# A change to a kernel

A Trainium2 kernel in Tile. Each change is traced through the code before it is run; then its result is given, and at the end why.

## The inputs

The reference program's inputs, by name, type and shape:

~~~text
x: float32 [2, 256, 256]
ctx_1024: float32 [2, 4096, 256]
mask_1x1xSxS2_if1: int32 [1, 1, 256, 4096]
mask_SxS2_ff0: float32 [256, 4096]
L0_xattn_Wq: float32 [256, 256]
L0_xattn_bq: float32 [256]
L0_xattn_Wk: float32 [256, 256]
L0_xattn_bk: float32 [256]
L0_xattn_Wv: float32 [256, 256]
L0_xattn_bv: float32 [256]
L0_xattn_Wo: float32 [256, 256]
L0_xattn_bo: float32 [256]
L0_attn_norm_w: float32 [256]
L0_attn_in_w: float32 [1024, 256]
L0_attn_in_b: float32 [1024]
L0_attn_dwa_k: float32 [512, 1, 4]
L0_attn_dwa_b: float32 [512]
L0_attn_A: float32 [512, 16]
L0_attn_Bm: float32 [16, 512]
L0_attn_sym_k: float32 [512, 1, 9]
L0_attn_sym_b: float32 [512]
L0_attn_pw_w: float32 [512, 512]
L0_attn_pw_b: float32 [512]
L0_attn_ha_w: float32 [256, 512]
L0_attn_ha_b: float32 [256]
L0_attn_hb_w: float32 [256, 512]
L0_attn_hb_b: float32 [256]
L0_attn_fuse_w: float32 [512, 512]
L0_attn_fuse_b: float32 [512]
L0_attn_out_w: float32 [256, 512]
L0_attn_out_b: float32 [256]
L0_ffn_ln1_g: float32 [256]
L0_ffn_ln1_b: float32 [256]
L0_ffn_w1: float32 [1024, 256]
L0_ffn_b1: float32 [1024]
L0_ffn_ln2_g: float32 [1024]
L0_ffn_ln2_b: float32 [1024]
L0_ffn_w2: float32 [256, 1024]
L0_ffn_b2: float32 [256]
L1_xattn_Wq: float32 [256, 256]
L1_xattn_bq: float32 [256]
L1_xattn_Wk: float32 [256, 256]
L1_xattn_bk: float32 [256]
L1_xattn_Wv: float32 [256, 256]
L1_xattn_bv: float32 [256]
L1_attn_Wq: float32 [256, 1024]
L1_attn_Wk: float32 [256, 1024]
L1_attn_Wv: float32 [256, 1024]
L1_attn_Wo: float32 [1024, 256]
L1_ffn_expert_embeddings: float32 [8, 256]
L1_ffn_first_linear: float32 [8, 512, 256]
L1_ffn_second_linear: float32 [8, 256, 512]
~~~

## The kernel

This version passes the check below. Parts that the changes do not touch are left out, as marked.

~~~python
from contextlib import ExitStack
import numpy as np
import concourse.bass as bass
import concourse.tile as tile
from concourse import mybir
from concourse.masks import make_identity
from concourse._compat import with_exitstack
F32 = mybir.dt.float32
BF16 = mybir.dt.bfloat16
I32 = mybir.dt.int32
AF = mybir.ActivationFunctionType
ALU = mybir.AluOpType
AX = mybir.AxisListType
P = 128
B = 2
S = 256
NTOK = B * S
NT = NTOK // P
D = 256
S2 = 4096
NKC = S2 // P
BIG = 3.0e38
# ... lines 23 to 26 left out
def interleave(*gens):
    live = list(gens)
    while live:
        for g in list(live):
            try:
                next(g)
            except StopIteration:
                live.remove(g)
class Kernel:
    def __init__(self, tc, T, out, ctx):
        self.tc, self.nc, self.T, self.out, self.ctx = tc, tc.nc, T, out, ctx
        nc = self.nc
        self.pers = ctx.enter_context(tc.tile_pool(name="pers", bufs=1))
        self.sm = ctx.enter_context(tc.tile_pool(name="sm", bufs=4))
        pers = self.pers
        self.x = pers.tile([P, NT, D], F32, name="x")
        self.xn = pers.tile([P, NT, D], F32, name="xn")
        self.xnT = pers.tile([P, 2, NTOK], F32, name="xnT")
# ... lines 45 to 47 left out
        self.ident = pers.tile([P, P], F32, name="ident")
        make_identity(nc, self.ident)
        self.identb = pers.tile([P, P], BF16, name="identb")
        nc.vector.tensor_copy(self.identb, self.ident)
# ... lines 52 to 56 left out
    def open_psum(self, ones, twos, accs=0):
        es = ExitStack()
        self.ps1, self.ps2, self.ps3 = (
            es.enter_context(self.tc.tile_pool(name=f"{n}{ones}", bufs=k, space=bass.MemoryType.PSUM)) if k else None
            for n, k in (("ps1", ones), ("ps2", twos), ("ps3", accs))
        )
        return es
    def bank(self, name):
        return self.ps1.tile([P, 512], F32, name=name, tag="ps1")
    def bank2(self, name):
        return self.ps2.tile([P, 2, 512], F32, name=name, tag="ps2")
    def evac(self, out, in_):
        self.flip ^= 1
        if self.flip:
            self.nc.vector.tensor_copy(out, in_)
        else:
            self.nc.scalar.copy(out, in_)
    def bcast_load(self, dst, src):
        n = src.shape[0]
        self.nc.sync.dma_start(dst, src.rearrange("(o n) -> o n", o=1).to_broadcast([P, n]))
    def rstd(self, out, var, eps):
        nc = self.nc
        n = var.shape[1]
        ve = self.sm.tile([P, NT], F32, name="ve", tag="ve")
        nc.vector.tensor_scalar(ve[:, :n], var, eps, None, ALU.add)
        nc.gpsimd.tensor_tensor(out, ve[:, :n], self.nhalf[:, :n], ALU.pow)
    def layernorm(self, dst, src, eps=1e-5):
        nc = self.nc
        mv = self.sm.tile([P, NT, 2], F32, name="mv", tag="mv")
        for t in range(NT):
            st = self.sm.tile([P, 6], F32, name="bst", tag="bst")
            nc.vector.bn_stats(st, src[:, t, :])
            nc.vector.bn_aggr(mv[:, t, :], st)
        rs = self.sm.tile([P, NT], F32, name="rs", tag="rs")
        self.rstd(rs, mv[:, :, 1], eps)
        for t in range(NT):
            nc.vector.tensor_scalar(
                dst[:, t, :], src[:, t, :], mv[:, t, 0:1], rs[:, t : t + 1], ALU.subtract, ALU.mult
            )
    def to_T(self, dst, src, scale=None):
        nc = self.nc
        for c in range(2):
            ps = self.bank("psT")
            for t in range(NT):
                nc.tensor.transpose(ps[:, t * P : (t + 1) * P], src[:, t, c * P : (c + 1) * P], self.ident)
            if scale is None:
                self.evac(dst[:, c, :], ps)
            else:
                nc.vector.tensor_scalar(dst[:, c, :], ps, scale[:, c : c + 1], None, ALU.mult)
    def project_T(self, w, m, rhs, nk, emit, width=NTOK):
        for i in range(m):
            ps = self.bank("psP")
            for k in range(nk):
                self.nc.tensor.matmul(ps[:, :width], lhsT=w(k, i), rhs=rhs[:, k, :], start=k == 0, stop=k == nk - 1)
            emit(i, ps[:, :width])
# ... lines 112 to 130 stand in the diff
        nc.sync.dma_start(wo, T["x0_wo"])
        bo = a1.tile([P, D], F32, name="bo")
# ... lines 133 to 301 stand in the diff
    def slot(self, name, shape):
        n = int(np.prod(shape))
        assert n <= 1024
        t = self.ring.tile([P, 1024], F32, name=name, tag="w")[:, :n]
        if len(shape) == 2:
            t = t.rearrange("p (a b) -> p a b", a=shape[0])
        elif len(shape) == 3:
            t = t.rearrange("p (a b c) -> p a b c", a=shape[0], b=shape[1])
        return t
    def load(self, src):
        t = self.slot("w", src.shape[1:])
        self.nc.sync.dma_start(t, src)
        return t
    def load_rows(self, src):
        t = self.slot("w", src.shape)
        self.bcast_load(t, src)
        return t
    def l0_attn(self):
        nc, T, tc = self.nc, self.T, self.tc
        es = ExitStack()
        b1 = es.enter_context(tc.tile_pool(name="b1", bufs=1))
# ... lines 323 to 340 left out
        self.layernorm(self.xn, self.x)
        h = b1.tile([P, NT, D], F32, name="h")
        mv = self.sm.tile([P, NT, 2], F32, name="mv", tag="mv")
        ms = self.sm.tile([P, NT], F32, name="ms", tag="ms")
        for t in range(NT):
            st = self.sm.tile([P, 6], F32, name="bst", tag="bst")
            nc.vector.bn_stats(st, self.xn[:, t, :])
            nc.vector.bn_aggr(mv[:, t, :], st)
        nc.vector.tensor_tensor(ms, mv[:, :, 0], mv[:, :, 0], ALU.mult)
        nc.vector.tensor_tensor(ms, ms, mv[:, :, 1], ALU.add)
        rs = self.sm.tile([P, NT], F32, name="rs", tag="rs")
        self.rstd(rs, ms, 1e-6)
        for t in range(NT):
            nc.vector.tensor_scalar(h[:, t, :], self.xn[:, t, :], rs[:, t : t + 1], None, ALU.mult)
        hT = b1.tile([P, 2, NTOK], F32, name="hT")
        self.to_T(hT, h, scale=nw)
        PAD = 4
        val = b1.tile([P, 4, B, S + 2 * PAD], F32, name="val")
        nc.gpsimd.memset(val[:, :, :, 0:PAD], 0.0)
        nc.gpsimd.memset(val[:, :, :, PAD + S :], 0.0)
        gate = b1.tile([P, 4, NTOK], F32, name="gate")
        def in_out(i, ps):
            if i < 4:
                nc.scalar.activation(
                    val[:, i, :, PAD : PAD + S], ps.rearrange("p (b s) -> p b s", b=B), AF.Identity,
                    bias=in_b[:, 4 + i : 5 + i],
                )
            else:
                nc.scalar.activation(gate[:, i - 4, :], ps, AF.Sigmoid, bias=in_b[:, i - 4 : i - 3])
        self.project_T(lambda k, i: w_in[k][:, ((i + 4) % 8) * P : ((i + 4) % 8 + 1) * P], 8, hT, 2, in_out)
        def conv(name, taps, n, bias, off):
            y = b1.tile([P, 4, B, S], F32, name=name)
            for c in range(4):
                nc.vector.tensor_scalar(
                    y[:, c], val[:, c, :, off : off + S], taps[:, c, 0:1], bias[:, c : c + 1], ALU.mult, ALU.add
                )
                for k in range(1, n):
                    nc.vector.scalar_tensor_tensor(
                        y[:, c], val[:, c, :, off + k : off + k + S], taps[:, c, k : k + 1], y[:, c],
                        ALU.mult, ALU.add,
# ... lines 381 to 384 left out
        ps = self.bank("psA")
# ... lines 386 to 388 left out
        nc.scalar.copy(a16[:, 0, :], ps[:16, :])
        a2 = b1.tile([P, 4, NTOK], F32, name="a2t")
        self.project_T(lambda k, i: bm[:, i * P : (i + 1) * P], 4, a16, 1, lambda i, ps: self.evac(a2[:, i, :], ps))
        cat = b1.tile([P, 4, NTOK], F32, name="cat")
        def ha_out(i, ps):
            nc.scalar.activation(cat[:, i, :], ps, AF.Identity, bias=ha_b[:, i : i + 1])
        self.project_T(lambda k, i: w_ha[:, k, i * P : (i + 1) * P], 2, a2, 4, ha_out)
        sg = b1.tile([P, 4, NTOK], F32, name="sg")
        for c in range(4):
            nc.scalar.activation(sg[:, c, :], yb[:, c, :], AF.Sigmoid)
            nc.vector.tensor_tensor(sg[:, c, :], sg[:, c, :], yb[:, c, :], ALU.mult)
        pw = b1.tile([P, 4, NTOK], F32, name="pw")
        def pw_out(i, ps):
            nc.scalar.activation(pw[:, i, :], ps, AF.Identity, bias=pw_b[:, i : i + 1])
        self.project_T(lambda k, i: w_pw[k // 2][:, k % 2, i * P : (i + 1) * P], 4, sg, 4, pw_out)
        def hb_out(i, ps):
            nc.scalar.activation(cat[:, 2 + i, :], ps, AF.Identity, bias=hb_b[:, i : i + 1])
        self.project_T(lambda k, i: w_hb[:, k, i * P : (i + 1) * P], 2, pw, 4, hb_out)
        y = b1.tile([P, 4, NTOK], F32, name="y")
        def fuse_out(i, ps):
            nc.vector.scalar_tensor_tensor(y[:, i, :], ps, fuse_b[:, i : i + 1], gate[:, i, :], ALU.add, ALU.mult)
        self.project_T(lambda k, i: w_fu[k // 2][:, k % 2, i * P : (i + 1) * P], 4, cat, 4, fuse_out)
        for t in range(NT):
            ps = self.bank("psO")[:, :D]
# ... lines 413 to 416 left out
            tmp = self.sm.tile([P, D], F32, name="tmp", tag="tmp", bufs=2)
            nc.vector.tensor_tensor(tmp, self.xn[:, t, :], out_b, ALU.add)
# ... lines 419 to 421 left out
    def quantize_weight(self, pool, w, n, name):
        nc = self.nc
        tot = self.sm.tile([P, len(w)], F32, name="tot", tag="tot")
        for i, t in enumerate(w):
            nc.vector.tensor_reduce(
                tot[:, i : i + 1], t, AX.X if len(t.shape) == 2 else AX.XY, ALU.add, apply_absolute_value=True
            )
        ps = self.bank("psW")
# ... lines 430 to 434 left out
        nc.vector.tensor_scalar(mean, ps[:, 0:1], 1.0 / n, 1e-5, ALU.mult, ALU.max)
        sc = self.sm.tile([P, 1], F32, name="wsc", tag="wsc")
        nc.vector.reciprocal(sc, mean)
        outs = []
        for i, t in enumerate(w):
            q = pool.tile([P] + list(t.shape[1:]), BF16, name=f"q_{name}_{i}")
            nc.vector.tensor_scalar(t, t, sc, 1.0, ALU.mult, ALU.min)
            nc.vector.tensor_scalar(t, t, -1.0, ROUND, ALU.max, ALU.add)
            nc.vector.tensor_scalar(q, t, -ROUND, None, ALU.add)
            outs.append(q)
        return outs, mean
    def quantize_act(self, q, h, mean, fac):
        nc = self.nc
        am = self.sm.tile([P, 1], F32, name="am", tag="am")
        nc.vector.tensor_reduce(am, h, AX.X, ALU.max, apply_absolute_value=True)
        nc.vector.tensor_scalar(am, am, 1e-5, None, ALU.max)
        sc = self.sm.tile([P, 1], F32, name="asc", tag="asc")
        nc.vector.reciprocal(sc, am)
        nc.vector.tensor_scalar(sc, sc, 127.0, None, ALU.mult)
        nc.vector.tensor_scalar(fac, am, mean, 1.0 / 127.0, ALU.mult, ALU.mult)
        nc.vector.tensor_scalar(h, h, sc, 127.0, ALU.mult, ALU.min)
        nc.vector.tensor_scalar(h, h, -128.0, ROUND, ALU.max, ALU.add)
        nc.vector.tensor_scalar(q, h, -ROUND, None, ALU.add)
    def l0_ffn(self):
        nc, T, tc = self.nc, self.T, self.tc
        H = 1024
        es = ExitStack()
        f1 = es.enter_context(tc.tile_pool(name="f1", bufs=1))
        f2 = es.enter_context(tc.tile_pool(name="f2", bufs=2))
# ... lines 464 to 472 left out
        (q1, m1) = self.quantize_weight(f1, w1, D * H, "w1")
        self.layernorm(self.xn, self.x)
        hn = f1.tile([P, NT, D], F32, name="hn")
        self.layernorm(hn, self.xn)
        def first(t):
            h = hn[:, t, :]
            nc.vector.tensor_tensor(h, h, g1, ALU.mult)
            nc.vector.tensor_tensor(h, h, be1, ALU.add)
            qa = f2.tile([P, D], BF16, name="qa", tag="qa")
            fac = self.sm.tile([P, 1], F32, name="fac", tag="fac")
            self.quantize_act(qa, h, m1, fac)
            psT = self.ps1.tile([P, 2, P], BF16, name="psTb", tag="ps1")
            for k in range(2):
                nc.tensor.transpose(psT[:, k, :], qa[:, k * P : (k + 1) * P], self.identb)
            qT = f2.tile([P, 2, P], BF16, name="qTb", tag="qTb")
            nc.scalar.copy(qT, psT)
            ps = self.bank2("psH")
# ... lines 490 to 494 left out
            h2 = f2.tile([P, H], F32, name="h2", tag="h2", bufs=4)
            nc.vector.scalar_tensor_tensor(h2, ps.rearrange("p a b -> p (a b)"), fac, b1, ALU.mult, ALU.add)
            nc.scalar.activation(h2, h2, AF.Gelu)
            return h2
        def second(t, h2):
            st = self.sm.tile([P, 2, 6], F32, name="bst2", tag="bst2")
            for n in range(2):
                nc.vector.bn_stats(st[:, n, :], h2[:, n * 512 : (n + 1) * 512])
            mv = self.sm.tile([P, 2], F32, name="mv2", tag="mv2")
            nc.vector.bn_aggr(mv, st)
# ... lines 505 to 528 left out
    def l1_xattn(self):
        nc, T, tc = self.nc, self.T, self.tc
        es = ExitStack()
        c1 = es.enter_context(tc.tile_pool(name="c1", bufs=1))
        c2 = es.enter_context(tc.tile_pool(name="c2", bufs=2))
# ... lines 534 to 538 left out
        bv = c1.tile([P, D], F32, name="bv1")
# ... lines 540 to 551 left out
        ps = self.bank("psB")
# ... lines 553 to 563 left out
        def scores(t, ctxT, mask, res):
            sc = c2.tile([P, S2], F32, name="sc", tag="sc")
            for kb in range(8):
                ps = self.bank2("psS1")[:, 0, :]
                for k in range(2):
                    nc.tensor.matmul(
                        ps, lhsT=qk[:, k, t * P : (t + 1) * P], rhs=ctxT[kb][:, k, :], start=k == 0, stop=k == 1
                    )
                nc.vector.scalar_tensor_tensor(
                    sc[:, kb * 512 : (kb + 1) * 512], ps, sb[:, t : t + 1],
                    mask[kb // 2][:, (kb % 2) * 512 : (kb % 2 + 1) * 512], ALU.add, ALU.add,
                )
                yield
            nm = self.sm.tile([P, 1], F32, name="nm1", tag="nm1")
            nc.vector.tensor_reduce(nm, sc, AX.X, ALU.max, negate=True)
            su = self.sm.tile([P, 1], F32, name="su1", tag="su1")
            nc.scalar.activation(sc, sc, AF.Exp, bias=nm, accum_out=su)
            rc = self.sm.tile([P, 1], F32, name="rc1", tag="rc1")
            nc.vector.reciprocal(rc, su)
            res.append((sc, rc))
        def weigh(t, sc, rc, cn):
            av = self.bank("av1")[:, :D]
            def add(i, pT):
                for c in range(4):
                    nc.tensor.matmul(
                        av, lhsT=pT[:, c, :], rhs=cn[i][:, c, :], start=i + c == 0, stop=i == 7 and c == 3
                    )
            before = None
            for i in range(8):
                ps = self.bank2("psT1")[:, 0, :]
                for c in range(4):
                    nc.tensor.transpose(
                        ps[:, c * P : (c + 1) * P], sc[:, (4 * i + c) * P : (4 * i + c + 1) * P], self.ident
                    )
                pT = c2.tile([P, 4, P], F32, name="pT", tag="pT", bufs=3)
                self.evac(pT.rearrange("p a b -> p (a b)"), ps)
                if before is not None:
                    add(*before)
                before = (i, pT)
                yield
            add(*before)
            u = c2.tile([P, D], F32, name="u", tag="u")
            nc.vector.tensor_scalar(u, av, rc, None, ALU.mult)
            ps = self.bank2("psU")[:, 0, 0:D]
            for k in range(2):
                nc.tensor.transpose(ps[:, k * P : (k + 1) * P], u[:, k * P : (k + 1) * P], self.ident)
            uT = c2.tile([P, 2, P], F32, name="uT", tag="uT")
            nc.vector.tensor_copy(uT.rearrange("p a b -> p (a b)"), ps)
            ps = self.bank2("psO1")[:, 0, 0:D]
            for k in range(2):
                nc.tensor.matmul(ps, lhsT=uT[:, k, :], rhs=wv[:, k, :], start=k == 0, stop=k == 1)
            nc.vector.tensor_tensor(self.x[:, t, :], self.x[:, t, :], bv, ALU.add)
            nc.vector.tensor_tensor(self.x[:, t, :], self.x[:, t, :], ps, ALU.add)
        masks, res, last = [], [], []
        for b in range(B):
            ctxT = [self.load(T["ctxT"][b, :, :, kb * 512 : (kb + 1) * 512]) for kb in range(8)]
# ... lines 620 to 630 left out
    def l1_attn(self):
        nc, T, tc = self.nc, self.T, self.tc
# ... lines 633 to 643 left out
            r = d1.tile([P, 8, NTOK], F32, name=n + "T")
# ... lines 645 to 664 left out
        d2 = es.enter_context(tc.tile_pool(name="d2", bufs=2))
# ... lines 666 to 676 left out
        qT, kT = rT["q"], rT["k"]
        def softmax(b, hg):
            causal = hg < 2
            probs = []
            for qc in range(2):
                nk = P * (qc + 1) if causal else S
                st = self.bank2("psS2").rearrange("p a (h k) -> p (a h) k", h=2)
# ... lines 684 to 697 left out
                nm = self.sm.tile([P, 4], F32, name="nm4", tag="nm4")
# ... lines 699 to 705 left out
                rc = self.sm.tile([P, 4], F32, name="rc4", tag="rc4")
                nc.vector.reciprocal(rc, su)
                nc.vector.tensor_tensor(
                    p[:, :, :nk], p[:, :, :nk], rc.unsqueeze(2).to_broadcast([P, 4, nk]), ALU.mult
                )
                probs.append(p)
            return probs
        def weigh(b, hg, probs):
            causal = hg < 2
            blocks = [(0, 0), (0, 1), (1, 1)] if causal else [(0, 0), (0, 1), (1, 0), (1, 1)]
            nb = len(blocks) * P
            ot = self.bank("ot").rearrange("p (h s) -> p h s", h=2)
            for par in range(2):
                psT = self.bank2("psT2")
                for hh in range(2):
                    for n, (kc, qc) in enumerate(blocks):
                        nc.tensor.transpose(
                            psT[:, hh, n * P : (n + 1) * P],
                            probs[qc][:, 2 * par + hh, kc * P : (kc + 1) * P], self.ident,
                        )
                pT = d2.tile([P, 2, 512], F32, name="pT2", tag="pT2", bufs=2)
                self.evac(pT[:, :, :nb], psT[:, :, :nb])
                for hh in range(2):
                    h = 4 * hg + 2 * hh + par
                    for kc in range(2):
                        q0 = P if causal and kc == 1 else 0
                        nc.tensor.matmul(
                            ot[64 * par : 64 * par + 64, hh, q0:],
                            lhsT=v[:, 2 * b + kc, 64 * h : 64 * h + 64],
                            rhs=pT[:, hh, kc * S : kc * S + S - q0],
                            start=kc == 0, stop=kc == 1,
                        )
            self.evac(oT[:, 2 * hg : 2 * hg + 2, b * S : (b + 1) * S], ot)
        groups = [(b, hg) for b in range(B) for hg in range(4)]
        before = None
        for gr in [*groups, None]:
            probs = softmax(*gr) if gr else None
            if before:
                weigh(*before)
            before = gr and (*gr, probs)
        for t in range(NT):
            ps = self.bank2("psO2")[:, 0, 0:D]
# ... lines 748 to 753 left out
    def l1_ffn(self):
        nc, T, tc = self.nc, self.T, self.tc
        E, CAP = 8, 64
        cst = self.cst
        es = ExitStack()
        e1 = es.enter_context(tc.tile_pool(name="e1", bufs=1))
        e2 = es.enter_context(tc.tile_pool(name="e2", bufs=2))
# ... lines 761 to 764 left out
        self.layernorm(self.xn, self.x)
        self.to_T(self.xnT, self.xn)
        ps = self.bank("psD").rearrange("p (t e) -> p t e", e=E)
        for t in range(NT):
            for k in range(2):
                nc.tensor.matmul(
                    ps[:, t, :], lhsT=self.xnT[:, k, t * P : (t + 1) * P], rhs=emb[:, k, :], start=k == 0, stop=k == 1
# ... lines 772 to 775 left out
        before = cst[:, C_LT : C_LT + E * E].rearrange("p (a b) -> p a b", a=E)
        for t in range(NT):
            row = dot[:, t, :].unsqueeze(1).to_broadcast([P, E, E])
            col = dot[:, t, :].unsqueeze(2).to_broadcast([P, E, E])
            gt = e2.tile([P, E, E], F32, name="gt", tag="gt")
            eq = e2.tile([P, E, E], F32, name="eq", tag="eq")
            nc.vector.tensor_tensor(gt, row, col, ALU.is_gt)
            nc.vector.tensor_tensor(eq, row, col, ALU.is_equal)
            nc.vector.tensor_tensor(eq, eq, before, ALU.mult)
            nc.vector.tensor_tensor(gt, gt, eq, ALU.add)
            nc.vector.tensor_reduce(rank[:, t, :], gt, AX.X, ALU.add)
        sel = e1.tile([P, NT, E], F32, name="selx")
        nc.vector.tensor_scalar(sel, rank, 1.5, None, ALU.is_lt)
        mx = e1.tile([P, NT], F32, name="mxd")
        nc.vector.tensor_reduce(mx, dot, AX.X, ALU.max)
        wt = e1.tile([P, NT, E], F32, name="wt")
        nc.vector.tensor_tensor(wt, dot, mx.unsqueeze(2).to_broadcast([P, NT, E]), ALU.subtract)
        nc.scalar.activation(wt, wt, AF.Exp)
        nc.vector.tensor_tensor(wt, wt, sel, ALU.mult)
        su = e1.tile([P, NT], F32, name="sud")
        nc.vector.tensor_reduce(su, wt, AX.X, ALU.add)
        nc.vector.reciprocal(su, su)
        nc.vector.tensor_tensor(wt, wt, su.unsqueeze(2).to_broadcast([P, NT, E]), ALU.mult)
        one = e1.tile([P, NT, E], F32, name="one")
        nc.vector.tensor_scalar(one, wt, 0.0, None, ALU.is_gt)
        ps = self.bank("psC").rearrange("p (t e) -> p t e", e=E)
# ... lines 802 to 808 left out
        nc.vector.tensor_tensor(place, ps[:, 0:NT, :], one, ALU.mult)
# ... lines 810 to 813 left out
        for t in range(NT):
            nc.vector.tensor_tensor(
                pick[:, t], cst[:, C_IOTA : C_IOTA + CAP].unsqueeze(1).to_broadcast([P, E, CAP]),
                place[:, t, :].unsqueeze(2).to_broadcast([P, E, CAP]), ALU.is_equal,
            )
            wp = e1.tile([P, E, CAP], F32, name=f"wp{t}")
            nc.vector.tensor_tensor(
                wp, pick[:, t], wt[:, t, :].unsqueeze(2).to_broadcast([P, E, CAP]), ALU.mult
            )
            wps.append(wp)
        gT = e1.tile([P, 2, E * CAP], F32, name="gT")
        for c in range(2):
            ps = self.bank("psG")
            for t in range(NT):
                nc.tensor.matmul(
                    ps, lhsT=self.xn[:, t, c * P : (c + 1) * P], rhs=pick[:, t].rearrange("p e s -> p (e s)"),
                    start=t == 0, stop=t == NT - 1,
                )
            self.evac(gT[:, c, :], ps)
        for pr in range(E // 2):
            ps = self.bank("psW")
            for t in range(NT):
                nc.tensor.transpose(
                    ps[:, t * P : (t + 1) * P], wps[t][:, 2 * pr : 2 * pr + 2, :].rearrange("p e s -> p (e s)"),
                    self.ident,
                )
            self.evac(wpT[:, pr, :], ps)
        ex = e1.tile([P, E // 2, D], F32, name="ex")
        for pr in range(E // 2):
            po = self.bank("psE")[:, 0:D]
            for i in range(2):
                e = 2 * pr + i
                ps = self.bank2("psI")[:, 0, 0 : 4 * CAP].rearrange("p (c s) -> p c s", c=4)
# ... lines 847 to 858 left out
            self.evac(ex[:, pr, :], po)
        out = self.out.rearrange("b (t p) d -> p (b t) d", p=P)
        for t in range(NT):
            ps = self.bank("psF")[:, 0:D]
# ... lines 863 to 870 left out
def tile_perceiver(ctx: ExitStack, tc: tile.TileContext, T, out):
    k = Kernel(tc, T, out, ctx)
    with k.open_psum(3, 2, 1):
        k.l0_xattn()
    ctx.enter_context(k.open_psum(2, 3))
# ... lines 876 to 881 left out
def constants():
# ... lines 883 to 885 left out
        if m % 64 < 32:
            c[m + 32, C_ROT + m] = -1.0
        else:
            c[m - 32, C_ROT + m] = 1.0
    c[:, C_TRI : C_TRI + P] = p[:, None] <= p[None, :]
    c[:, C_CAUS : C_CAUS + P] = np.where(p[None, :] <= p[:, None], 0.0, -BIG)
    inv = np.float32(1.0) / np.power(np.float32(10000.0), np.arange(0, 64, 2, dtype=np.float32) / np.float32(64))
    ang = np.arange(S, dtype=np.float32)[None, :] * inv.astype(np.float32)[p % 32][:, None]
    c[:, C_COS : C_COS + S] = np.cos(ang)
    c[:, C_SIN : C_SIN + S] = np.sin(ang)
    c[:, C_IOTA : C_IOTA + 64] = np.arange(64)
    e = np.arange(8)
    c[:, C_OWN : C_OWN + 8] = p[:, None] // 16 == e[None, :]
    c[:, C_LT : C_LT + 64] = (e[None, :] < e[:, None]).reshape(-1)
    return c
def chunks(a):
    return a.reshape(-1, P, *a.shape[1:]).swapaxes(0, 1)
def layout(i):
    t = {"x": i["x"], "cst": constants()}
    ctx = i["ctx_1024"]
    t["ctxT"] = ctx.transpose(0, 2, 1).reshape(B, 2, P, S2).swapaxes(1, 2)
# ... lines 907 to 912 stand in the diff
    p = np.arange(P)
    own = np.where((p[:, None] % 32) // 16 == np.arange(2)[None, :], np.float32(0.25), np.float32(0.0))
    b4 = {n: np.tile(i[f"L0_xattn_b{n}"].reshape(8, 32).T, (4, 1)) for n in "qk"}
    t["x0_b"] = np.concatenate([b4["q"], b4["k"], own], axis=1)
    t["x0_sel"] = (p[:, None] % 32 == np.arange(17)[None, :]).astype(np.float32)
    t["x0_wo"] = chunks(i["L0_xattn_Wo"].T)
    t["x0_bv"], t["x0_bo"] = i["L0_xattn_bv"], i["L0_xattn_bo"]
    a = {k[8:]: v for k, v in i.items() if k.startswith("L0_attn_")}
    t["a0_in"] = chunks(a["in_w"].T)
    t["a0_A"], t["a0_Bm"] = chunks(a["A"]), a["Bm"]
    for n in ("pw", "ha", "hb", "fuse", "out"):
        t[f"a0_{n}"] = chunks(a[n + "_w"].T)
    t["a0_out_b"] = a["out_b"]
    cols = [chunks(a[n]) for n in ("norm_w", "in_b", "dwa_b", "sym_b", "pw_b", "fuse_b", "ha_b", "hb_b")]
    cols += [chunks(a["dwa_k"][:, 0]).reshape(P, 16), chunks(a["sym_k"][:, 0]).reshape(P, 36)]
    small = np.zeros((P, 88), np.float32)
    cols = np.concatenate(cols, axis=1)
    small[:, : cols.shape[1]] = cols
    t["a0_small"] = small
    f = {k[7:]: v for k, v in i.items() if k.startswith("L0_ffn_")}
    t["f0_w1"], t["f0_w2"] = chunks(f["w1"].T), chunks(f["w2"].T)
# ... lines 934 to 944 left out
    t["m_w1"] = i["L1_ffn_first_linear"].transpose(2, 0, 1).reshape(2, P, 8, 512).transpose(1, 2, 0, 3)
    t["m_w2"] = i["L1_ffn_second_linear"].transpose(2, 0, 1).reshape(4, P, 8, D).transpose(1, 2, 0, 3)
    return {k: np.ascontiguousarray(v) for k, v in t.items()}
def kernel(**inputs):
    import concourse.bacc as bacc
    from concourse.bass_utils import run_bass_kernel_spmd
    nc = bacc.Bacc("TRN2", target_bir_lowering=False, num_devices=1)
    arrays, T = {}, {}
    for name, a in layout({k: np.asarray(v) for k, v in inputs.items()}).items():
        arrays[f"in_{name}"] = a
        T[name] = nc.dram_tensor(f"in_{name}", a.shape, mybir.dt.from_np(a.dtype), kind="ExternalInput").ap()
    out = nc.dram_tensor("out_0", (B, S, D), F32, kind="ExternalOutput").ap()
# ... lines 957 to 960 left out
~~~

## The check

Each version is built for the chip and then run in the instruction-level simulator with its race detector on. The run must end, and the outputs must be finite and agree with the reference within bounds. A version can fail by a data race, a semaphore race, a deadlock, NaN or inf, wrong values, a read of memory that it has not written, or a refusal by the build. The simulator fills memory that was never written with NaN and refuses most reads of bytes that still belong to an earlier tile. Tile gives a tile its slot at its first write; tiles of one tag take their slots in the order in which the code first writes them, while other ready work may be reordered; a deadlock over slots is found when the kernel is built.

## Change 1, to the kernel above

~~~diff
--- before.py
+++ after.py
@@ -112,19 +112,51 @@
     def l0_xattn(self):
         nc, T, tc = self.nc, self.T, self.tc
         H, HD, VD, QK = 16, 16, 17, S2 // 4
+        NP = H // 2
         es = ExitStack()
         a1 = es.enter_context(tc.tile_pool(name="a1", bufs=1))
         a2 = es.enter_context(tc.tile_pool(name="a2", bufs=2))
-        wq = a1.tile([P, 2, 8, P], F32, name="wq4")
+        wq = a1.tile([P, 2, NP, P], F32, name="wq4")
         nc.sync.dma_start(wq, T["x0_wq"])
         w = a1.tile([P, 2, 2, D], F32, name="wkv")
         nc.sync.dma_start(w, T["x0_wkv"])
         bias = a1.tile([P, 18], F32, name="bqk0")
         nc.sync.dma_start(bias, T["x0_b"])
-        bk, own = bias[:, 8:16], bias[:, 16:18]
-        bq = a1.tile([P, 16], F32, name="bq0")
+        bq, bk, own = bias[:, 0:8], bias[:, 8:16], bias[:, 16:18]
+        def load_ctx(b):
+            src = T["ctxT"][b].rearrange("p a (r c) -> p a r c", r=4)
+            tiles = {}
+            for c in range(2):
+                for k in range(2):
+                    t = a1.tile([P, 4, 512], F32, name="ctx0", tag="ctx0", bufs=4)
+                    nc.sync.dma_start(t, src[:, k, :, c * 512 : (c + 1) * 512])
+                    tiles[k, c] = t
+            return tiles
+        ctx = {0: load_ctx(0)}
+        madd = a1.tile([P, 2, S2], BF16, name="madd")
+        any_ = a1.tile([P, 2], F32, name="any")
+        for qc in range(2):
+            for c in range(4):
+                ks = slice(c * 1024, (c + 1) * 1024)
+                mi = a2.tile([P, 1024], I32, name="mi", tag="p", bufs=6)
+                nc.gpsimd.dma_start(mi, T["x0_mask"][qc * P : (qc + 1) * P, ks])
+                nc.vector.tensor_scalar(madd[:, qc, ks], mi, 0, -BIG, ALU.is_equal, ALU.mult)
+            nc.vector.tensor_reduce(any_[:, qc : qc + 1], madd[:, qc, :], AX.X, ALU.max)
+            nc.vector.tensor_scalar(any_[:, qc : qc + 1], any_[:, qc : qc + 1], -1.0, None, ALU.is_gt)
+            nc.vector.tensor_scalar(madd[:, qc, :], madd[:, qc, :], any_[:, qc : qc + 1], None, ALU.mult)
+        self.layernorm(self.xn, self.x)
+        self.to_T(self.xnT, self.xn)
+        ps = self.bank("psA")[:, 0:S]
+        for qc in range(2):
+            nc.tensor.matmul(
+                ps[:, qc * P : (qc + 1) * P], lhsT=any_[:, qc : qc + 1].to_broadcast([P, P]), rhs=self.ident,
+                start=True, stop=True,
+            )
+        oab = a1.tile([P, 2, S], F32, name="oab")
         for i in range(2):
-            nc.vector.tensor_scalar(bq[:, i::2], bias[:, 0:8], own[:, i : i + 1], None, ALU.mult)
+            nc.vector.tensor_scalar(oab[:, i], ps, own[:, i : i + 1], None, ALU.mult)
+        none = a1.tile([P, S], F32, name="none")
+        nc.vector.tensor_scalar(none, ps, 0.5, 3.0e38, ALU.is_lt, ALU.mult)
         bv = a1.tile([P, D], F32, name="bv")
         self.bcast_load(bv, T["x0_bv"])
         wo = a1.tile([P, 2, D], F32, name="wo")
@@ -133,169 +165,217 @@
         self.bcast_load(bo, T["x0_bo"])
         sel = a1.tile([P, VD], F32, name="sel")
         nc.sync.dma_start(sel, T["x0_sel"])
-        madd = a1.tile([P, 2, S2], BF16, name="madd")
-        for c in range(4):
-            qc, k0 = c // 2, (c % 2) * 2048
-            mi = a2.tile([P, 2048], I32, name="mi", tag="sc0", bufs=6)
-            nc.gpsimd.dma_start(mi, T["x0_mask"][qc * P : (qc + 1) * P, k0 : k0 + 2048])
-            nc.vector.tensor_scalar(madd[:, qc, k0 : k0 + 2048], mi, 0, -BIG, ALU.is_equal, ALU.mult)
-        self.layernorm(self.xn, self.x)
-        self.to_T(self.xnT, self.xn)
-        def project(b):
-            qz = a1.tile([P, H, S], F32, name="qz", tag="qz")
-            for hp in range(8):
-                ps = self.bank("psQ")[:, 0:S]
-                for k in range(2):
+        oneb = a1.tile([P, P], BF16, name="oneb")
+        nc.vector.memset(oneb, 1.0)
+        split = [a1.tile([P, 4, 4, 32], BF16, name=f"split{i}") for i in range(2)]
+        for t in split:
+            nc.vector.memset(t, 0.0)
+        keep = a1.tile([P, 8, 4, S], BF16, name="keep")
+        def make_keep():
+            for j in range(8):
+                mi = a2.tile([P, 4, S], I32, name="mi", tag="p", bufs=6)
+                nc.gpsimd.dma_start(mi, T["x0_maskT"][:, j])
+                nc.vector.tensor_scalar(keep[:, j], mi, 0, 3.0e38, ALU.not_equal, ALU.mult)
+                nc.gpsimd.tensor_tensor(
+                    keep[:, j], keep[:, j], none.unsqueeze(1).to_broadcast([P, 4, S]), ALU.max
+                )
+                yield
+        def project_q(u, qz):
+            b, hp = divmod(u, NP)
+            ps = self.bank("psQ")[:, 0:S]
+            for k in range(2):
+                nc.tensor.matmul(
+                    ps, lhsT=wq[:, k, hp, :], rhs=self.xnT[:, k, b * S : (b + 1) * S], start=k == 0, stop=k == 1
+                )
+            nc.vector.scalar_tensor_tensor(
+                qz, ps.unsqueeze(1).to_broadcast([P, 2, S]), bq[:, hp : hp + 1], oab, ALU.add, ALU.mult
+            )
+        def project_k(u, kT, c):
+            b, hp = divmod(u, NP)
+            ps = self.bank("psK")
+            for k in range(2):
+                for r in range(4):
                     nc.tensor.matmul(
-                        ps, lhsT=wq[:, k, hp, :], rhs=self.xnT[:, k, b * S : (b + 1) * S], start=k == 0, stop=k == 1
-                    )
-                nc.vector.tensor_scalar(
-                    qz[:, 2 * hp, :], ps, own[:, 0:1], bq[:, 2 * hp : 2 * hp + 1], ALU.mult, ALU.add
-                )
-                nc.scalar.activation(
-                    qz[:, 2 * hp + 1, :], ps, AF.Identity, bias=bq[:, 2 * hp + 1 : 2 * hp + 2], scale=own[:, 1:2]
-                )
-            kT = a1.tile([P, 8, QK], F32, name="kT", tag="kT")
-            vf = a1.tile([P, NKC * H * VD + 16], F32, name="v", tag="v")
-            v = vf[:, : NKC * H * VD].rearrange("p (n h s) -> p n h s", n=NKC, h=H)
+                        ps[32 * r : 32 * r + 32], lhsT=w[:, 0, k, 32 * hp : 32 * hp + 32], rhs=ctx[b][k, c][:, r],
+                        start=k == 0, stop=k == 1, tile_position=(0, 32 * r),
+                    )
+            nc.scalar.activation(kT[:, c * 512 : (c + 1) * 512], ps, AF.Identity, bias=bk[:, hp : hp + 1])
+        def project_v(b, j):
+            n = 4 * H * VD
+            vf = a1.tile([P, n + 16], F32, name="v", tag="v", bufs=9)
+            v = vf[:, :n].rearrange("p (r h s) -> p r h s", r=4, h=H)
             nc.gpsimd.memset(v[:, :, :, HD:VD], 1.0)
-            nc.gpsimd.memset(vf[:, NKC * H * VD :], 0.0)
-            src = T["ctxT"][b].rearrange("p a (r c) -> p a r c", r=4)
-            for c in range(4):
-                cx = a2.tile([P, 2, 4, 256], F32, name="cx", tag="sc0", bufs=6)
-                for k in range(2):
-                    nc.sync.dma_start(cx[:, k], src[:, k, :, c * 256 : (c + 1) * 256])
-                for hp in range(8):
-                    ps = self.bank("psK")[:, 0:256]
+            nc.gpsimd.memset(vf[:, n:], 0.0)
+            c, j4 = divmod(j, 4)
+            for a in range(2):
+                ps = self.bank("psV").rearrange("p (r e) -> p r e", r=2)
+                for i in range(2):
                     for k in range(2):
-                        for r in range(4):
-                            nc.tensor.matmul(
-                                ps[32 * r : 32 * r + 32], lhsT=w[:, 0, k, 32 * hp : 32 * hp + 32], rhs=cx[:, k, r],
-                                start=k == 0, stop=k == 1, tile_position=(0, 32 * r),
-                            )
-                    nc.scalar.activation(
-                        kT[:, hp, c * 256 : (c + 1) * 256], ps, AF.Identity, bias=bk[:, hp : hp + 1]
-                    )
+                        nc.tensor.matmul(
+                            ps[:, i, :], lhsT=ctx[b][k, c][:, 2 * a + i, j4 * P : (j4 + 1) * P], rhs=w[:, 1, k, :],
+                            start=k == 0, stop=k == 1,
+                        )
+                nc.scalar.copy(
+                    v[:, 2 * a : 2 * a + 2, :, 0:HD], ps.rearrange("p r (h s) -> p r h s", s=HD)
+                )
+            return vf
+        def take_max(u, mx, msh):
+            nm = self.sm.tile([P, 4], F32, name="nm0", tag="nm0")
+            nc.vector.tensor_reduce(nm, mx, AX.X, ALU.max, negate=True)
+            sp = split[u % 2]
+            for i in range(3):
+                nc.vector.tensor_copy(sp[:, :, :, i], nm.unsqueeze(2).to_broadcast([P, 4, 4]))
+                if i < 2:
+                    rest = self.sm.tile([P, 4], F32, name="rest", tag="rest")
+                    nc.vector.tensor_tensor(rest, nm, sp[:, :, 0, i], ALU.subtract)
+                    nm = rest
+            ps = self.bank("psM")
+            for i in range(4):
+                nc.tensor.matmul(
+                    ps[:, i * P : (i + 1) * P], lhsT=sp[:, i].rearrange("p r c -> p (r c)"), rhs=self.identb,
+                    start=True, stop=True,
+                )
+            nc.scalar.copy(msh, ps)
+        def max_part(st, qz, kT, par, qc, c, a):
+            cs = slice(c * 512, (c + 1) * 512)
+            for i in range(2):
+                rows = slice(64 * a + 32 * i, 64 * a + 32 * i + 32)
+                nc.tensor.matmul(
+                    st[:, i, :], lhsT=qz[rows, par, qc * P : (qc + 1) * P], rhs=kT[rows, cs],
+                    start=True, stop=True, tile_position=(rows.start, 0),
+                )
+        def max_out(st, mx, par, qc, c, a):
+            junk = a2.tile([P, 2, 512], BF16, name="junk", tag="junk", bufs=1)
+            add = madd[:, qc, a * 2048 : (a + 1) * 2048].rearrange("p (r k) -> p r k", r=2)
+            nc.vector.tensor_tensor_reduce(
+                out=junk, in0=st, in1=add[:, :, c * 512 : (c + 1) * 512], scale=1.0, scalar=-3.4e38,
+                op0=ALU.add, op1=ALU.max, accum_out=mx[:, 2 * par + qc, 2 * c + a : 2 * c + a + 1],
+            )
+        def weights_part(qz, kT, msh, r, j, p):
+            rows = slice(32 * r, 32 * r + 32)
+            st = self.bank("sT")
+            nc.tensor.matmul(
+                st, lhsT=oneb[32 * r : 32 * r + 3, :], rhs=msh[32 * r : 32 * r + 3, :], start=True, stop=False,
+                tile_position=(32 * r, 0),
+            )
+            nc.tensor.matmul(
+                st, lhsT=kT[rows, j * P : (j + 1) * P], rhs=qz[rows].rearrange("p h q -> p (h q)"),
+                start=False, stop=True, tile_position=(32 * r, 0),
+            )
+            nc.scalar.activation(p[:, :, r % 2, :], st.rearrange("p (h q) -> p h q", h=2), AF.Exp)
+        def mask_part(p, a, j):
+            on = nc.gpsimd if a == 0 or j % 4 == 3 else nc.vector
+            pf = p.rearrange("p h r q -> p h (r q)")
+            kf = keep[:, j, 2 * a : 2 * a + 2].rearrange("p r q -> p (r q)")
+            on.tensor_tensor(pf, pf, kf.unsqueeze(1).to_broadcast([P, 2, 2 * S]), ALU.min)
+        def weigh(av, vf, ps, hp, j):
+            for par in range(2):
                 for r in range(4):
-                    ps = self.bank("psV").rearrange("p (c e) -> p c e", c=2)
-                    for i in range(2):
-                        for k in range(2):
-                            nc.tensor.matmul(
-                                ps[:, i, :], lhsT=cx[:, k, r, i * P : (i + 1) * P], rhs=w[:, 1, k, :],
-                                start=k == 0, stop=k == 1,
-                            )
-                    for i in range(2):
-                        nc.vector.tensor_tensor(
-                            v[:, r * 8 + c * 2 + i, :, 0:HD],
-                            ps[:, i, :].rearrange("p (h s) -> p h s", s=HD),
-                            bv.rearrange("p (h s) -> p h s", s=HD),
-                            ALU.add,
-                        )
-            return qz, kT, vf
-        def scores(qz, kT, h, res):
-            hp = h // 2
-            for qc in range(2):
-                sc = [a2.tile([P, 2, QK], F32, name="sc0", tag="sc0", bufs=6) for _ in range(2)]
-                mx = self.sm.tile([P, 4], F32, name="mx0", tag="mx0")
-                for c in range(2):
-                    cs = slice(c * 512, (c + 1) * 512)
-                    st = [self.bank2("st") for _ in range(2)]
-                    for r in range(4):
-                        rows = slice(32 * r, 32 * r + 32)
-                        nc.tensor.matmul(
-                            st[r // 2][:, r % 2, :],
-                            lhsT=qz[rows, h, qc * P : (qc + 1) * P], rhs=kT[rows, hp, cs],
-                            start=True, stop=True, tile_position=(32 * r, 0),
-                        )
-                    for a in range(2):
-                        add = madd[:, qc, a * 2048 : (a + 1) * 2048].rearrange("p (r k) -> p r k", r=2)
-                        nc.vector.tensor_tensor_reduce(
-                            out=sc[a][:, :, cs], in0=st[a], in1=add[:, :, cs], scale=1.0, scalar=-3.4e38,
-                            op0=ALU.add, op1=ALU.max, accum_out=mx[:, 2 * c + a : 2 * c + a + 1],
-                        )
-                    if c == 1:
-                        nm = self.sm.tile([P, 1], F32, name="nm0", tag="nm0")
-                        nc.vector.tensor_reduce(nm, mx, AX.X, ALU.max, negate=True)
-                        for t in sc:
-                            f = t.rearrange("p r k -> p (r k)")
-                            nc.scalar.activation(f, f, AF.Exp, bias=nm)
-                        res.append(sc)
-                    yield
-        def weigh(vf, h, res, cxo):
-            av = self.ps3.tile([P, S], F32, name="av", tag="av")
-            queue = []
-            def add(n0, pts):
-                for n in range(n0, n0 + 8):
-                    j = n % 4
-                    o = (n * H + h) * VD
+                    o = (r * H + 2 * hp + par) * VD
                     nc.tensor.matmul(
-                        av[32 * j : 32 * j + 32, :], lhsT=vf[:, o : o + 32], rhs=pts[(n - n0) // 2][:, n % 2, :],
-                        start=n < 4, stop=n >= NKC - 4, tile_position=(0, 32 * j),
-                    )
-            for i in range(4):
-                if queue:
-                    add(*queue.pop())
-                pts = []
-                for m in range(4):
-                    ps = self.bank("psT0").rearrange("p (n q) -> p n q", n=2)
-                    for n2 in range(2):
-                        n = 8 * i + 2 * m + n2
-                        for qc in range(2):
-                            nc.tensor.transpose(
-                                ps[:, n2, qc * P : (qc + 1) * P],
-                                res[qc][n // 16].rearrange("p r k -> p (r k)")[:, (n % 16) * P : (n % 16 + 1) * P],
-                                self.ident,
-                            )
-                    pT = a2.tile([P, 2, S], F32, name="pT0", tag="pT0", bufs=6)
-                    self.evac(pT, ps)
-                    pts.append(pT)
-                queue.append((8 * i, pts))
-                yield
-            add(*queue.pop())
-            avs = a2.tile([P, S], F32, name="avs", tag="avs")
-            nc.vector.tensor_copy(avs, av)
-            ps = self.bank("psO").rearrange("p (n q) -> p n q", n=2)
-            for qc in range(2):
-                nc.tensor.matmul(
-                    ps[:, qc, 0:VD], lhsT=avs[:, qc * P : (qc + 1) * P], rhs=sel, start=True, stop=True
-                )
-            rc = self.sm.tile([P, 2], F32, name="rc0", tag="rc0")
+                        av[32 * r : 32 * r + 32, par, :], lhsT=vf[:, o : o + 32],
+                        rhs=ps[r // 2][:, par, r % 2, :],
+                        start=j == 0 and par == 0, stop=j == 7, tile_position=(0, 32 * r), skip_group_check=True,
+                    )
+        def collect(av, cxo, hp):
+            avs = a2.tile([P, 2, S], F32, name="avs", tag="avs", bufs=1)
+            nc.scalar.copy(avs, av)
+            yield
+            ps = self.bank("psC").rearrange("p (n s) -> p n s", n=4)
+            for par in range(2):
+                for qc in range(2):
+                    nc.tensor.matmul(
+                        ps[:, 2 * par + qc, 0:VD], lhsT=avs[:, par, qc * P : (qc + 1) * P], rhs=sel,
+                        start=True, stop=True,
+                    )
+            rc = self.sm.tile([P, 4], F32, name="rc0", tag="rc0")
             nc.vector.reciprocal(rc, ps[:, :, HD])
-            nc.vector.tensor_tensor(
-                cxo[:, :, h, :], ps[:, :, 0:HD], rc.unsqueeze(2).to_broadcast([P, 2, HD]), ALU.mult
-            )
-            yield
+            for par in range(2):
+                nc.vector.tensor_tensor(
+                    cxo[:, :, 2 * hp + par, :], ps[:, 2 * par : 2 * par + 2, 0:HD],
+                    rc[:, 2 * par : 2 * par + 2].unsqueeze(2).to_broadcast([P, 2, HD]), ALU.mult,
+                )
         def project_out(b, cxo):
             for qc in range(2):
                 t = 2 * b + qc
+                cf = cxo[:, qc].rearrange("p h s -> p (h s)")
+                nc.vector.tensor_tensor(cf, cf, bv, ALU.add)
                 ps = self.bank("psX")[:, 0:D]
-                cf = cxo[:, qc].rearrange("p h s -> p (h s)")
                 for k in range(2):
                     nc.tensor.transpose(ps[:, k * P : (k + 1) * P], cf[:, k * P : (k + 1) * P], self.ident)
                 cT = a2.tile([P, 2, P], F32, name="cT", tag="cT")
-                self.evac(cT.rearrange("p a b -> p (a b)"), ps)
+                nc.scalar.copy(cT.rearrange("p a b -> p (a b)"), ps)
                 ps = self.bank("psO")[:, 0:D]
                 for k in range(2):
                     nc.tensor.matmul(ps, lhsT=cT[:, k, :], rhs=wo[:, k, :], start=k == 0, stop=k == 1)
                 nc.vector.tensor_tensor(self.x[:, t, :], self.x[:, t, :], bo, ALU.add)
                 nc.vector.tensor_tensor(self.x[:, t, :], self.x[:, t, :], ps, ALU.add)
-        def later(n, gen):
-            for _ in range(n):
                 yield
-            yield from gen
-        for b in range(B):
-            qz, kT, vf = project(b)
-            cxo = a2.tile([P, 2, H, HD], F32, name="cxo", tag="cxo")
-            lives = []
-            for h in range(H):
-                res = []
-                lives = [later(5, weigh(vf, h, res, cxo)), *lives, scores(qz, kT, h, res)]
-                for _ in range(4):
-                    for g in list(lives):
-                        if next(g, lives) is lives:
-                            lives.remove(g)
-            interleave(*lives)
-            project_out(b, cxo)
+        NU = B * NP
+        kT, qz, mx, msh, av, vf, cxo, pt = {}, {}, {}, {}, {}, {}, {}, {}
+        def prepare(u):
+            kT[u] = a1.tile([P, QK], F32, name="kT", tag="kT", bufs=4)
+            qz[u] = a1.tile([P, 2, S], F32, name="qz", tag="qz", bufs=4)
+            project_q(u, qz[u])
+            yield
+            for c in range(2):
+                project_k(u, kT[u], c)
+                yield
+        interleave(prepare(0))
+        slow = [make_keep()]
+        for g in range(8 * NU + 11):
+            u, i = divmod(g, 8)
+            if i == 0 and u + 1 < NU:
+                slow.append(prepare(u + 1))
+            if i == 0 and u == NP - 2:
+                ctx[1] = load_ctx(1)
+            if g < 8:
+                vf[0, g] = project_v(0, g)
+            w8 = g - 8 * NP - 1
+            if 1 <= w8 <= 8:
+                vf[1, w8 - 1] = project_v(1, w8 - 1)
+            for s in list(slow):
+                if next(s, slow) is slow:
+                    slow.remove(s)
+            s1 = None
+            if u < NU:
+                par, qc, c = i // 4, (i // 2) % 2, i % 2
+                if i == 0:
+                    mx[u] = self.sm.tile([P, 4, 4], F32, name="mx0", tag="mx0")
+                s1 = (par, qc, c)
+            u2, j = divmod(g - 9, 8)
+            s2 = 0 <= u2 < NU
+            if i == 0 and 0 <= u - 1 < NU:
+                msh[u - 1] = a2.tile([P, 2 * S], BF16, name="msh", tag="msh")
+                take_max(u - 1, mx[u - 1], msh[u - 1])
+            p2 = [a2.tile([P, 2, 2, S], F32, name="p", tag="p", bufs=6) for _ in range(2)] if s2 else None
+            for a in range(2):
+                if s1:
+                    st = self.bank2("st")
+                    max_part(st, qz[u], kT[u], *s1, a)
+                if s2:
+                    for r in range(2 * (1 - a), 2 * (1 - a) + 2):
+                        weights_part(qz[u2], kT[u2], msh[u2], r, j, p2[1 - a])
+                if s1:
+                    max_out(st, mx[u], *s1, a)
+            if s2:
+                for a in (1, 0):
+                    mask_part(p2[a], a, j)
+                pt[u2, j] = p2
+            u3, j3 = divmod(g - 10, 8)
+            if 0 <= u3 < NU:
+                b3, hp3 = divmod(u3, NP)
+                if j3 == 0:
+                    av[u3] = self.ps3.tile([P, 2, S], F32, name="av", tag="av")
+                    if hp3 == 0:
+                        cxo[b3] = a2.tile([P, 2, H, HD], F32, name="cxo", tag="cxo")
+                weigh(av[u3], vf[b3, j3], pt.pop((u3, j3)), hp3, j3)
+                if j3 == 7:
+                    slow.append(collect(av[u3], cxo[b3], hp3))
+                    if hp3 == NP - 1:
+                        interleave(*slow)
+                        slow = [project_out(b3, cxo[b3])]
+        interleave(*slow)
         es.close()
     def open_ring(self):
         self.ring = self.ctx.enter_context(self.tc.tile_pool(name="ring", bufs=24, side="right"))
@@ -907,6 +987,7 @@
     t["ctx"] = ctx.reshape(B, NKC, P, D).swapaxes(1, 2)
     m = i["mask_1x1xSxS2_if1"].reshape(S, S2)
     t["x0_mask"] = m
+    t["x0_maskT"] = m.T.reshape(4, 8, P, S).transpose(2, 1, 0, 3)
     wq = chunks(i["L0_xattn_Wq"].T).reshape(P, 2, 8, 1, 32)
     t["x0_wq"] = np.broadcast_to(wq, (P, 2, 8, 4, 32)).reshape(P, 2, 8, P)
     t["x0_wkv"] = np.stack([chunks(i[f"L0_xattn_W{n}"].T) for n in "kv"], axis=1)
~~~

### Trace

1. The hunks in order.
 - Setup: `wq` keeps its size (NP=8). `bq` becomes a slice of `bias`. `load_ctx` fills four `ctx0` slots (8 KiB each). The mask loads use tag `p`. New tiles are `any_`, `oab` and `none`.
 - Body: `oneb`, `split`, `keep` and per-chunk `v` tiles (9 slots). Scores are computed twice: once per query for the max, once transposed for the weights. `av` becomes `[P,2,S]` in ps3. One software pipeline runs over `g`.
 - Layout: `x0_maskT` is added.

2. Is the key order consistent? `m.T.reshape(4, 8, P, S).transpose(2, 1, 0, 3)` puts key r·1024+j·128+p at [p,j,r,:]. `kT` row group r, column j·128 is the same key, because `project_k` reads `ctx[b][k, c][:, r]`. `project_v` reads r=2a+i at c·512+j4·128, again r·1024+j·128. `madd` with a·2048+i·1024+c·512 also matches. The indices agree.

3. Are fully masked rows still uniform? `any_` is 0 there, `madd` becomes -3e38·0 = -0, and `oab` = 0 makes `qz` = `(ps+bq)*oab` zero. The scores are then 0 and the max 0, and `none` = 3e38 lifts `keep` so that min leaves 1. The matmul with `any_...to_broadcast([P, P])` against `ident` gives any_[n] in column n on every partition. Uniform weights follow, finite.

4. Is the max subtraction right? `take_max` writes three bf16 pieces into c=0..2 of `split`; the other 29 columns keep the memset zero. The identity matmul sends sp[n,i,r,c] to row 32r+c, column i·128+n. With i=2·par+qc that is par·256+q, the order of `qz` under `"p h q -> p (h q)"`. `oneb[32r:32r+3]` times `msh[32r:32r+3]` sums the pieces with `start=True, stop=False`, and the fp32 matmul adds onto the same bank and columns. Three 8-bit pieces hold an fp32 value to about its own precision. The exponent is at most about 0 for kept keys. Masked keys may exceed the max, but min with 0 removes them; only an exponent above about 88 would make inf, which 16-wide heads scaled by 0.25 give no reason to expect.

5. Does the shared `av` bank lose partial sums? `start=j == 0 and par == 0`: for each quadrant r, the par=0 matmul at j=0 clears the bits of the whole 2 KiB bank in that quadrant. Then par=1 comes without start, finds columns 256..511 clear and overwrites them; j=1..7 accumulate. The Trainium skill's PSUM page gives exactly this idiom for two groups in disjoint columns, first_mm on the first issued only. MATMULs stay in program order. Stale bits are closed by that first clear.

6. Do row tiles collide in PSUM? In `max_part`, i=0 and i=1 write different banks of `bank2`. In `weights_part` each r has its own `sT` tile, and both matmuls of a group use one row tile. Column tiles of `psK` and `av` share a bank but not a quadrant, which the PSUM page allows. A reused `sT` bank waits for its Exp. The banks add up to 3+4+1=8.

7. Is `ctx0` overwritten too early? At g=48 (u=6) `load_ctx(1)` is called after `prepare(7)` is appended but before its `project_k` at g=49 and 50, which still reads `ctx[0]`. A slot is taken at the first write, and the release depends on all accessors, those traced later included. The four DMAs therefore wait for those matmuls. Do these matmuls need the new DMA? No: u=7 gives b=0, and their `psK`, `kT` and `w` do not depend on it. `ctx[1]` is first needed by `prepare(8)` at g=56 and `project_v(1, ...)` at g=66. No later sync DMA in this phase is needed by the blocked readers. No cycle forms.

8. Slots of `v`: chunks 0..7 are made at g=0..7. Then w8=g-65 gives vf[1,0] at g=66 in the ninth slot, and vf[1,k] at g=66+k. vf[0,k-1] is last read where g-10=56+k-1, so g=65+k, one trip earlier. The first read of vf[1,0] is at g=74. The widest slice has o=(3·16+15)·17=1071, ending at 1103 of 1104, and the tail is memset.

9. Slots of `p`: eight `madd` loads, eight `keep` loads at g=0..7, then two per trip from g=9, read by `weigh` one trip later: four live of six. `p2[1]` is first written before `p2[0]`, harmless since slots come at first write. `keep[:, j]` is written at g=j and read at g=9+j.

10. `kT`/`qz`: u is read until g=8u+16, and u+1 is prepared from g=8u; three live of four. `msh[u-1]` is written at g=8u and read 8u+1..8u+8, two slots. `mx[u]` is complete at g=8u+7 before `take_max` at 8u+8. `split` alternates, and Tile orders the overwrite.

11. `av` has one slot. At g=8u+17 `collect` is appended, at 8u+18 the slow list copies `av` out before the new `weigh` writes it. For hp3=7, `interleave(*slow)` collects at once and then starts `project_out`. The final trip: u3=15, j3=7 at g=137; range(139) covers it, and the closing interleave finishes. `bv` added after normalising is equal, as the weights sum to one.

12. Operand rules: GpSimd touches `keep`, `none`, `p` and `v`, all SBUF. Each VectorE instruction has at most one PSUM tensor; paired SBUF inputs start at partition 0. `accum_out` is fp32, while `junk` is bf16 and only scratch; -3e38 plus a score stays inside bf16's range.

13. Space in bytes. Old a1 117004 plus a2 69632 = 186636. New a1: 8192+4096+72+32768+16384+8+2048+1024+1024+2048+1024+68+256+2048+16384+39744+16384+8192=151764; a2: 24576+2048+2048+4096+2048+2048=36864; together 188628. Growth is 1992 plus a few hundred in `sm`. The persistent tiles visible or implied are about 17 KiB, so the total without `sm` lies a few KiB below 208 KiB. The exact sizes of `cst` and `sm` are in left-out lines, so the margin cannot be formed fully; it appears to hold.

14. Forecast: no certain fault was met. The riskiest new access is the par=1 accumulation in `av` without its own start, closed by `start=j == 0 and par == 0` clearing the whole bank. The early `load_ctx(1)` is closed by release after all readers. The residual doubt is SBUF room. The version is expected to pass.

Verdict before the run: it passes the check (chance of passing: 77 in 100).

### Result

The version was refused by the build.

~~~text
AssertionError: tensor_tensor on nc.gpsimd: max with in0 dt.bfloat16, in1 dt.float32 and out dt.bfloat16 has no Pool-engine datapath: with a floating-point out the Pool engine runs only pow, or add, subtract and mult on floating-point inputs (neuron-cc: NCC_IBIR766 "the Pool engine only supports pow/add/subtract/mult for float TensorTensor", or NCC_IXCG966 / NCC_IXCG083 when in0 is a 32- or 64-bit integer); use nc.vector.tensor_tensor
  line 1039, in kernel: tile_perceiver(tc, T, out)
  line 954, in tile_perceiver: k.l0_xattn()
  line 338, in l0_xattn: if next(s, slow) is slow:
  line 179, in make_keep: nc.gpsimd.tensor_tensor(
~~~

## Trying a fix

The build refuses the `ALU.max` at line 179 in `make_keep`: `in0` is the bfloat16 `keep[:, j]`, `in1` the float32 `none`, `out` the bfloat16 `keep[:, j]`. With a floating-point output, a Pool `tensor_tensor` runs only pow, or add, subtract and mult on floating-point inputs. The change set this off by writing the max as `nc.gpsimd.tensor_tensor(`. Its `mask_part` makes the same slip: `on` is `nc.gpsimd` whenever `a == 0 or j % 4 == 3`, and the instruction is a floating-point `ALU.min` on float32 `p`. As written, both need an engine whose `tensor_tensor` has max and min. The message names `nc.vector.tensor_tensor`, and the other branch of `on` already uses it. Replacing min by a product would lose the clamp, since an infinite exponential times zero is NaN, so only the engine moves.

~~~diff
--- before.py
+++ after.py
@@ -177,5 +177,5 @@
                 nc.gpsimd.dma_start(mi, T["x0_maskT"][:, j])
                 nc.vector.tensor_scalar(keep[:, j], mi, 0, 3.0e38, ALU.not_equal, ALU.mult)
-                nc.gpsimd.tensor_tensor(
+                nc.vector.tensor_tensor(
                     keep[:, j], keep[:, j], none.unsqueeze(1).to_broadcast([P, 4, S]), ALU.max
                 )
@@ -265,8 +265,7 @@
             nc.scalar.activation(p[:, :, r % 2, :], st.rearrange("p (h q) -> p h q", h=2), AF.Exp)
         def mask_part(p, a, j):
-            on = nc.gpsimd if a == 0 or j % 4 == 3 else nc.vector
             pf = p.rearrange("p h r q -> p h (r q)")
             kf = keep[:, j, 2 * a : 2 * a + 2].rearrange("p r q -> p (r q)")
-            on.tensor_tensor(pf, pf, kf.unsqueeze(1).to_broadcast([P, 2, 2 * S]), ALU.min)
+            nc.vector.tensor_tensor(pf, pf, kf.unsqueeze(1).to_broadcast([P, 2, 2 * S]), ALU.min)
         def weigh(av, vf, ps, hp, j):
             for par in range(2):
~~~

Both operations leave Pool with the same operands and arithmetic, so neither can draw this refusal again. Their inputs all lie in SBUF from partition 0, and no tile or slot is added. VectorE gains work, but Tile orders it with the existing readers. The first refusal came while tracing the first trip, so everything after it is still unbuilt: the SBUF total, the mixed bf16 and fp32 accumulation in `sT`, and the shared `av` bank remain the risks. Chance of passing: 72 in 100.

The patched version passed the check.

The run confirms that nothing else in this version fails the check; the patched version was not run on a chip. The patch cures the fault for the check: each refused operation now sits on an engine that has it, with no order added. It gives up Pool's share of the masking, the eight max operations and ten of each sixteen min operations. The refusal never named the min, and no run tested that hunk alone.

## Why change 1 failed

The rule that decides is the build's: on Pool, a `tensor_tensor` with a floating-point output has no max or min, wherever its operands lie. Before the change, `l0_xattn` added the mask and took the maximum in `nc.vector.tensor_tensor_reduce`, and the printed Pool `tensor_tensor`, in `rstd`, uses `ALU.pow`. The Trainium skill's GPSIMD page advises VectorE for an elementwise max; the refusal is stricter.

On a chip. The build refuses this version, so no program exists and nothing reaches a chip.

The trace in hindsight. Step 12 went wrong: "GpSimd touches `keep`, `none`, `p` and `v`, all SBUF." It tested the memory space only and left the operation unchecked. The printed contrast with `ALU.pow` in `rstd` called for that check.

Steps 3 and 9 read the values and slots of `keep` correctly but not the legality of the instruction that fills it.

Step 7 has a small slip: at g=56 `prepare(8)` runs only `project_q`; `project_k` first needs `ctx[1]` at g=57. The finding on release is unaffected.

Step 10 undercounts `qz`: at g=8u, `prepare(u + 1)` writes `qz[u+1]` while `qz[u-2]` is still to be read in that trip, so four are live of four, not three. They still fit.

Step 13's sums recount to 186636 and 188628. The margin it left open is settled by the run: the patched version has the same tiles, and it builds.

Step 14's forecast of a pass was wrong. It names the `av` accumulation as the riskiest access and SBUF room as the residual doubt, and it does not weigh the operations given to Pool.

To carry over. When a change puts an elementwise `tensor_tensor` on GpSimd, check the ALU operation together with the input and output dtypes, not only that the operands lie in SBUF: with a floating-point out, Pool runs only pow, or add, subtract and mult on floating-point inputs, so max and min are refused.
